# A change to a kernel

A Trainium2 kernel in Tile. Each change is traced through the code before it is run; then its result is given, and at the end why.

## The inputs

From the reference program:

~~~python
kernel_name = 'mk_conv_attn_hybrid_d4_conv_nchw96_3f3673'
~~~

The reference program's inputs, by name, type and shape:

~~~text
x: float32 [4, 96, 64, 64]
L0_conv_Win: float32 [192, 96]
L0_conv_conv_w: float32 [192, 1, 3, 3]
L0_conv_conv_b: float32 [192]
L0_conv_sel_w: float32 [4, 38, 192]
L0_conv_dt_w: float32 [4, 192, 6]
L0_conv_dt_b: float32 [4, 192]
L0_conv_A_logs: float32 [768, 16]
L0_conv_Ds: float32 [768]
L0_conv_ln_g: float32 [192]
L0_conv_ln_b: float32 [192]
L0_conv_Wout: float32 [96, 192]
L1_conv_w1: float32 [576, 96]
L1_conv_g1: float32 [576]
L1_conv_b1: float32 [576]
L1_conv_m1: float32 [576]
L1_conv_v1: float32 [576]
L1_conv_wd: float32 [576, 1, 3, 3]
L1_conv_gd: float32 [576]
L1_conv_bd: float32 [576]
L1_conv_md: float32 [576]
L1_conv_vd: float32 [576]
L1_conv_w2: float32 [96, 576]
L1_conv_g2: float32 [96]
L1_conv_b2: float32 [96]
L1_conv_m2: float32 [96]
L1_conv_v2: float32 [96]
L2_attn_w1: float32 [192, 96]
L2_attn_bn1_gamma: float32 [192]
L2_attn_bn1_beta: float32 [192]
L2_attn_bn1_mean: float32 [192]
L2_attn_bn1_var: float32 [192]
L2_attn_r: float32 [192, 192]
L2_attn_i: float32 [192, 192]
L2_attn_rb: float32 [192]
L2_attn_ib: float32 [192]
L2_attn_w2: float32 [96, 192]
L2_attn_bn2_gamma: float32 [96]
L2_attn_bn2_beta: float32 [96]
L2_attn_bn2_mean: float32 [96]
L2_attn_bn2_var: float32 [96]
L2_ffn_W1: float32 [384, 96]
L2_ffn_b1: float32 [384]
L2_ffn_W2: float32 [96, 384]
L2_ffn_b2: float32 [96]
L3_attn_Wqkv: float32 [96, 288]
L3_attn_bqkv: float32 [288]
L3_attn_Wff: float32 [96, 96]
L3_attn_bff: float32 [96]
L3_ffn_W1: float32 [384, 96]
L3_ffn_b1: float32 [384]
L3_ffn_W2: float32 [96, 384]
L3_ffn_b2: float32 [96]
~~~

## The kernel

This version passes the check below. Parts that the changes do not touch are left out, as marked.

~~~python
# ... lines 1 to 4 stand in the diff
from concourse import mybir
from concourse._compat import with_exitstack
F32 = mybir.dt.float32
F16 = mybir.dt.float16
F8 = mybir.dt.float8e5
AF = mybir.ActivationFunctionType
ALU = mybir.AluOpType
AX = mybir.AxisListType
PSUM = bass.MemoryType.PSUM
B, C, H, W = 4, 96, 64, 64
L = H * W
K, NS, R, DI = 4, 16, 6, 192
# ... lines 17 to 19 left out
CH = 512
NCH = L // CH
RPC = CH // W
NTOK = L // 128
NI, NJ = DI // 32, NS // 4
ROWB = 256
KORDER = (0, 1, 3, 2)
SCAN = {"rep_d": 3, "rep_g": 3, "rep_BC": 5, "db": 3, "hc": 5}
POOL_C = (1, 3, 6, 8, 10)
# ... lines 29 to 36 stand in the diff
COLS = [
    ("convb_a", 1), ("convb_b", 1), ("ds_a", 4), ("ds_b", 4), ("one", 1),
    ("lng_a", 1), ("lng_b", 1), ("lnb_a", 1), ("lnb_b", 1),
    ("gd", 5), ("bd", 5), ("md", 5), ("vd", 5),
    ("g2", 1), ("b2", 1), ("m2", 1), ("v2", 1),
    ("bn2_g", 1), ("bn2_b", 1), ("bn2_m", 1), ("bn2_v", 1),
    ("f2_b1", 3), ("f2_b2", 1), ("f3_b1", 3), ("f3_b2", 1), ("bff", 1),
]
PREP = [("alog", 96), ("wd", 6 * NG)]
ROWS = [
    ("convw", 9 * DI), ("g1", HID), ("b1", HID), ("m1", HID), ("v1", HID), ("g2", C), ("v2", C),
    ("bn1_g", DI), ("bn1_b", DI), ("bn1_m", DI), ("bn1_v", DI), ("bn2_g", C), ("bn2_v", C),
    ("rd", DI), ("id", DI),
]
CST = [
    ("ident", 128), ("two", 128), ("cen_a", ROWB), ("cen_b", ROWB), ("stack", 32), ("diag", 32), ("grp", C), ("mean_a", C), ("mean_b", C),
    ("cen", 128), ("mean", 128), ("r1", 128), ("r2", 128), ("mask", C),
]
def _offsets(fields):
    at, out = 0, {}
    for name, n in fields:
        out[name] = slice(at, at + n)
# ... lines 59 to 65 left out
def hybrid_kernel(ctx: ExitStack, tc: tile.TileContext, a: dict):
    pe, ac, dv = ((lambda us, banks=0, ind=False, e=e: (e, us, banks, ind)) for e in ("pe", "act", "dve"))
    wait = lambda n: ("wait", n, 0, False)
    nc = tc.nc
    mm = nc.tensor.matmul
    act = nc.scalar.activation
    load = nc.sync.dma_start
# ... lines 73 to 79 left out
    alone = []
# ... lines 81 to 83 left out
    def bank(tag="mm", turn=True):
        if alone and tag == "mm" and turn:
            tag = turns(alone)
        if tag == "mm":
            held_banks[0] += 1
        return psum.tile([128, CH], F32, name=f"ps_{tag}", tag=tag, bufs=BANKS[tag])
    held_banks, freed = [0], [0]
    def free(n=1):
        held_banks[0] -= n
# ... lines 93 to 97 left out
    def const(name, rows=slice(0, 128)):
        return cst[rows, CS[name]]
    def col(name, i=0, rows=slice(0, 128)):
        at = COL[name].start + i
# ... lines 102 to 123 left out
    def big(name):
        return bp.tile([128, 6144], F32, name=name, tag="big", bufs=2)
# ... lines 126 to 128 left out
    def tmp(name, shape=(128, CH), dtype=F32):
        if alone and dtype == F32:
            tag = turns(spare)
            if tag in SCAN:
                return pair(tag)[:, 0, : shape[1]]
        return bp.tile(list(shape), dtype, name=name, tag="tmp", bufs=TMP)
    def arrival(name):
        return bp.tile([128, CH], F32, name=name, tag="in", bufs=IN)
    def images(name, shape, zero=None, sets=2):
# ... lines 138 to 147 left out
    d_y = [images(f"y{k}_", [NCH, 256, CH]) for k in range(K)]
    d_yt = images("yt_", [NCH, DI, CH])
    d_skip = images("skip_", [NCH, DI, CH], sets=B)
    d_x1 = images("x1_", [128, H + 2, W + 2], lambda t: store(t, a["padded"]))
# ... lines 152 to 154 left out
    def split(t):
        return t.rearrange("p (a b) -> p a b", a=RPC)
# ... lines 157 to 167 left out
    skips = small.tile([128, 2, 128], F32, name="skips")
    w1 = small.tile([128, HID], F32, name="w1")
# ... lines 170 to 186 left out
    def scratch(t):
        at = 0
        def take(parts, *shape):
# ... lines 190 to 195 left out
    def first_weights():
        take = scratch(big("weights"))
# ... lines 198 to 204 left out
        nc.vector.tensor_copy(ident16, const("ident", slice(0, C))[:, :C])
# ... lines 206 to 213 left out
        nc.vector.tensor_scalar(skips[:, 0], const("ident"), ds_a, None, ALU.mult)
        nc.vector.tensor_scalar(skips[:, 1], const("two"), ds_b, None, ALU.mult)
    def later_weights():
        for t, n in ((w1, "w1_t"), (w2, "w2_t"), (wkv, "wkv"), (wq, "wq_t"), (wff, "wff"), (wa2, "wa2_t")):
            load(t, a[n])
        take = scratch(big("weights"))
# ... lines 220 to 225 left out
        yield wait(4)
# ... lines 227 to 235 left out
        for wc, lo in ((wc_a, 0), (wc_b, 128)):
# ... lines 237 to 261 left out
        take = scratch(big("weights"))
# ... lines 263 to 271 left out
        for at in (0, 1):
            load(rib[64 * at : 64 * at + 1], a["rib"][at : at + 1])
        yield wait(4)
        n = 2 * NG
        dg = take(128, n, 32)
        for part in range(3):
# ... lines 278 to 283 left out
            yield wait(1)
            store(diags[:, n * part : n * part + n, :], dg)
            yield wait(2)
# ... lines 287 to 302 left out
        for at in (0, 1):
            nc.vector.tensor_scalar(rib[64 * at : 64 * at + 1], rib[64 * at : 64 * at + 1], 64.0, None, ALU.mult)
        take = scratch(big("weights"))
        floats = []
        for n in ("f2", "f3"):
            w1f, w2f = take(128, FF), take(128, 3, C)
            load(w1f, a[f"{n}_w1_t"])
            load(w2f, a[f"{n}_w2_t"])
            floats.append((w1f, w2f))
        yield wait(3)
        for n, (w1f, w2f), (wq1, wq2, bq) in zip(("f2", "f3"), floats, ffn):
            yield dv(1.5)
# ... lines 315 to 322 left out
    def later(out, t):
        to_store.append((out, t))
    def flush():
        while to_store:
            store(*to_store.pop(0))
    def ahead(n, first, items):
        items, got = list(items), []
        for i, item in enumerate(items):
# ... lines 331 to 336 stand in the diff
        load(t, a["x"][b][:, chunk(c)])
        return t
    def arriving(b):
        return ahead(2, lambda c: fetch_image(b, c, arrival), range(NCH))
    def group_norm(b, chunks):
        st = tmp("st")[:C, : NCH * nc.vector.BN_STATS_DIM].rearrange("p (c s) -> p c s", c=NCH)
        for c, t in chunks:
            if c == 0:
                yield wait(2)
            yield dv(0.7)
            nc.vector.bn_stats(st[:, c, :], t)
        mv = bp.tile([C, 2], F32, name="gn_mv", bufs=1)
        yield dv(0.2)
        nc.vector.bn_aggr(mv, st.rearrange("p c s -> p (c s)"))
        grp = const("grp", slice(0, C))
        gm = norms_of[b] = small.tile([C, 4], F32, name=f"gn{b}")
        yield pe(0.3, 1)
        p = bank()
        mm(p[:C, 0:1], lhsT=grp, rhs=mv[:, 0:1], start=True, stop=True)
        yield dv(0.4)
        nc.vector.tensor_copy(gm[:, 0:1], p[:C, 0:1])
        free()
        nc.vector.tensor_sub(gm[:, 1:2], mv[:, 0:1], gm[:, 0:1])
        nc.vector.scalar_tensor_tensor(gm[:, 1:2], gm[:, 1:2], gm[:, 1:2], mv[:, 1:2], ALU.mult, ALU.add)
        yield pe(0.3, 1)
        p = bank()
# ... lines 363 to 368 left out
    def normalised(b, chunks, there):
        for c, t in chunks:
            if c == 0 and b > 0:
                yield wait(2)
# ... lines 373 to 376 left out
    def input_conv(b, u, c, there, done):
        while not there.issuperset(range(min(c + 3, NCH))):
            yield wait(1)
# ... lines 380 to 383 left out
        for e in (0, 1):
# ... lines 385 to 389 left out
            yield ac(0.6)
            act(ua[:, chunk(c + e)], p, AF.Identity, bias=col("convb_a"))
            free()
        for t in range(9):
            yield pe(0.9, int(t == 0), True)
            if t == 0:
                p = bank()
            for e in (0, 1):
                mm(p[64 * e : 64 * e + 64], lhsT=taps[:, t, 128:DI], rhs=window(t, c + e), start=t == 0, stop=t == 8)
        for e in (0, 1):
            for dup in (0, 64):
                yield ac(0.6)
                act(ub[dup : dup + 64, chunk(c + e)], p[64 * e : 64 * e + 64], AF.Identity,
                    bias=col("convb_b", rows=slice(64 * e, 64 * e + 64)))
        free()
        yield ac(4.8)
        with tc.high_priority():
            cs = slice(c * CH, (c + 2) * CH)
            act(ua[:, cs], ua[:, cs], AF.Silu)
            last = act(ub[:, cs], ub[:, cs], AF.Silu)
            with tc.issue_after(last.ins) if clock[0] < 0 else nullcontext():
                nc.scalar.preload_act_table_set("natural_log_exp_and_others")
        for e in (c, c + 1):
            later(d_skip[b][e][:128], ua[:, chunk(e)])
            later(d_skip[b][e][128:], ub[:64, chunk(e)])
# ... lines 415 to 422 stand in the diff
        mm(p, lhsT=sel[:, o, 0, :], rhs=view(ua, o, c), start=True, stop=False)
        mm(p, lhsT=sel[:, o, 1, :], rhs=view(ub, o, c), start=False, stop=True)
        yield ac(0.7)
        xd = tmp("xd")
        act(xd, p, AF.Identity, bias=col("one"))
        free()
        for e in (0, 1):
            later(d_bc[o + 2 * e][i][c], xd[64 * e : 64 * e + 2 * NS])
        for part in range(3):
            yield pe(0.9, 1, part > 0)
            p = bank()
            if part < 2:
                mm(p, lhsT=dtw[:, o + 2 * part, 0:128], rhs=xd, start=True, stop=True)
                at = [(slice(0, 128), o + 2 * part, slice(0, 128))]
            else:
                for e in (0, 1):
                    mm(p[64 * e : 64 * e + 64], lhsT=dtw[:, o + 2 * e, 128:DI], rhs=xd, start=True, stop=True)
                at = [(slice(64 * e, 64 * e + 64), o + 2 * e, slice(128, DI)) for e in (0, 1)]
            yield ac(0.65)
            z = tmp("z")
            act(z, p, AF.Abs)
            yield ac(0.65)
            act(z, z, AF.Exp, scale=-1.0)
            yield ac(0.65)
            act(z, z, AF.Ln, bias=1.0)
            yield dv(0.7)
            nc.vector.scalar_tensor_tensor(p, p, 0.0, z, ALU.max, ALU.add)
            yield dv(0.85)
            g = tmp("g")
# ... lines 452 to 458 stand in the diff
                later(d_delta[k][i][c][ch], z[rows])
        traced[b].add((o, c))
    def turn(b):
        im = b % 2
        while scanned[b] < 3 * NCH:
            yield wait(1)
        parts = [big("ya"), big("yb")]
        for lo in (0, 128):
# ... lines 467 to 529 stand in the diff
    def output_norm(b, c, x, y):
        im = b % 2
        q = []
        for lo in (0, 128):
            yield pe(1.8, 1, lo > 0)
            p = bank()
            mm(p, lhsT=const("cen_a")[:, lo : lo + 128], rhs=y[0], start=True, stop=False)
            mm(p, lhsT=const("cen_b")[:, lo : lo + 128], rhs=y[1], start=False, stop=True)
            yield ac(0.7)
            s = tmp("sq")
            act(s, p, AF.Square)
            free()
            q.append(s)
        yield pe(1.8, 1)
        v = bank()
        mm(v[:C], lhsT=const("mean_a"), rhs=q[0], start=True, stop=False)
        mm(v[:C], lhsT=const("mean_b"), rhs=q[1], start=False, stop=True)
        yield ac(1.3)
        r = q[0]
        rsqrt(r[:C], v[:C])
        free()
        yield pe(1.8, 1, True)
        po = bank()
        mm(po[:C], lhsT=wc_a, rhs=y[0], start=True, stop=False)
        mm(po[:C], lhsT=wc_b, rhs=y[1], start=False, stop=True)
        yield dv(0.7)
        nc.vector.tensor_mul(po[:C], r[:C], po[:C])
        yield dv(0.75)
        nc.vector.scalar_tensor_tensor(x[:C], po[:C], wout_bias, x[:C], ALU.add, ALU.add)
        free()
# ... lines 560 to 568 stand in the diff
            ring = held["h"][:, : 8 * 8 * (W + 2)].rearrange("p (s r w) -> p s r w", s=8, r=8)
            held["wd"] = held["w"][:, : 6 * NG * 32].rearrange("p (g o x m) -> p g o x m", g=NG, o=2, x=3)
            held["ring"] = ring
            at = [(held["h"], 8 * 8 * (W + 2) + n * CH) for n in range(3)]
            at += [(held["w"], 6 * NG * 32 + 18 * (W + 2) + n * CH) for n in range(2)]
            held["spare"] = [t[:, lo : lo + CH] for t, lo in at]
# ... lines 575 to 620 stand in the diff
                po = bank()
                for q in range(NQ):
                    if q == NQ - 1:
                        yield pe(1.8)
                    mm(po[:C], lhsT=w2[:, q, :], rhs=h2[2 * q + out], start=q == 0, stop=False)
                mm(po[:C], lhsT=w2[:, NQ + out, :], rhs=h2[2 * NQ], start=False, stop=True)
                for half in (0, 1):
                    yield dv(0.6)
                    nc.vector.scalar_tensor_tensor(
                        o[half].rearrange("p (r o w) -> p r o w", o=2, w=W)[:C, :, out, :],
                        split(po[:C])[:, 4 * half : 4 * half + 4, :], t2,
# ... lines 632 to 645 stand in the diff
            for _ in range(NCH):
                while not to_norm:
# ... lines 648 to 654 stand in the diff
        mm(p, lhsT=const("cen", slice(0, x.shape[0])), rhs=x, start=True, stop=True)
        yield ac(0.7)
        r = tmp("r")
        act(r, p, AF.Square)
        yield pe(0.9, 1)
        v = bank()
        mm(v, lhsT=const("mean"), rhs=r, start=True, stop=True)
        yield ac(1.3)
        rsqrt(r, v)
        free()
        yield dv(0.85)
        if out.dtype == F8:
            nc.vector.tensor_tensor(out, r, p, ALU.mult, saturate=False)
        else:
            nc.vector.tensor_mul(out, split(r[:rows]), split(p[:rows]))
        free()
    def feed_forward(x, weights):
        wq1, wq2, bq = weights
        xq = tmp("xq", (128, CH), F8)
        yield from layer_norm(x[:C], xq)
        hq = tmp("hq", (128, 3, CH), F8)
        for m in range(3):
            yield pe(0.5, 1, m > 0)
            p = bank()
            mm(p, lhsT=wq1[:, m * 128 : (m + 1) * 128], rhs=xq, start=True, stop=True)
            yield ac(0.65)
# ... lines 681 to 685 left out
            yield ac(0.65)
            nc.scalar.activation(hq[:, m, :], acc, AF.Copy, saturate=False)
        yield pe(1.4, 1)
        p = bank()
        for m in range(3):
            mm(p[:C], lhsT=wq2[:, m, :], rhs=hq[:, m, :], start=m == 0, stop=m == 2)
        yield ac(0.65)
        acc = tmp("acc16", (128, CH), F16)
        nc.scalar.copy(acc[:C], p[:C])
        free()
        yield ac(0.65)
        act(acc[:C], acc[:C], AF.Identity, bias=bq[:C, 3:4])
        yield pe(1.4, 1)
        p = bank()
        mm(p[:C], lhsT=ident16, rhs=acc[:C], start=True, stop=False)
        mm(p[:C], lhsT=const("ident", slice(0, C))[:, :C], rhs=x[:C], start=False, stop=True)
        yield ac(0.65)
        nc.scalar.copy(x[:C], p[:C])
        free()
    def load_x(src, c):
        x = arrival("xc")
        load(x[:C], src[:C, chunk(c)])
        return x
    def spectral(b, hh):
        im = b % 2
# ... lines 711 to 787 stand in the diff
    halves_of = {}
    def layers_2_and_3(b):
        im = b % 2
        small_sums = {}
        def layer_2(c):
            x, first = load_x(d_x2[im], c), load_x(d_half[im], c)
            yield wait(3)
            yield pe(2.7, 1)
            p = bank()
            mm(p[:C], lhsT=wa2[:C, 0, :], rhs=first[:C], start=True, stop=False)
            mm(p[:C], lhsT=wa2[:, 1, :], rhs=halves_of[b][:, chunk(c)], start=False, stop=False)
            mm(p[:C], lhsT=const("ident", slice(0, C))[:, :C], rhs=x[:C], start=False, stop=True)
            yield ac(0.65)
            act(x[:C], p[:C], AF.Identity, bias=ta2)
            free()
            yield from feed_forward(x, ffn[0])
            later(d_x4[im][:C, chunk(c)], x[:C])
            yield from layer_norm(x[:C], xn_rows(c, C), C)
            kv = [tmp("kv"), tmp("kv")]
            for half, t in enumerate(kv):
                yield pe(0.9, 1, half > 0)
                p = bank()
# ... lines 810 to 818 left out
            for n in range(4):
                of = kv[n // 2][:, 2 * C * (n % 2) : 2 * C * (n % 2) + 2 * C]
# ... lines 821 to 828 left out
        def product():
            vk = small_sums["vk"]
            yield dv(0.2)
            nc.vector.tensor_mul(vk, vk, const("mask", slice(0, C)))
            yield pe(0.3, 1)
            p = bank()
            mm(p[:C, :C], lhsT=vk, rhs=wff, start=True, stop=True)
            yield dv(0.2)
            m1 = tmp("m1")[:C, :C]
            nc.vector.tensor_copy(m1, p[:C, :C])
            free()
            yield pe(0.3, 1)
            p = bank()
            mm(p[: C + 1, :C], lhsT=wq, rhs=m1, start=True, stop=True)
            yield dv(0.2)
            nc.vector.tensor_copy(m2[: C + 1], p[: C + 1, :C])
            free()
        def layer_3(c):
            x = load_x(d_x4[im], c)
            yield wait(3)
            yield pe(1.8, 1)
            p = bank()
            mm(p[:C], lhsT=m2, rhs=xn_rows(c), start=True, stop=False)
            mm(p[:C], lhsT=const("ident", slice(0, C))[:, :C], rhs=x[:C], start=False, stop=True)
            yield ac(0.65)
            act(x[:C], p[:C], AF.Identity, bias=col("bff", rows=slice(0, C)))
            free()
            yield from feed_forward(x, ffn[1])
            later(a["out"][b][:, chunk(c)], x[:C])
        return [
            Stage("spectral", 1, spectral(b, 0)),
# ... lines 860 to 866 stand in the diff
        def memory():
            u.extend([big("ua")[:, :L], big("ub")[:, :L]])
            if b > 0:
                yield from normalised(b, arriving(b), there)
                return
            chunks = [(c, fetch_image(b, c, tmp)) for c in range(NCH)]
            load(cst[:, CS["grp"]], a["cst"][:, CS["grp"]])
            load(cols, a["cols"])
            first_weights()
            yield from group_norm(b, chunks)
            yield from normalised(b, chunks, there)
        streams = [memory()]
        for c in range(0, NCH, 2):
            streams.append(input_conv(b, u, c, there, done))
            for e in (c, c + 1):
                streams.append(scan_inputs(b, u, 0, e, done))
        streams += [scan_inputs(b, u, 1, c, done) for c in range(NCH)]
        return [Stage("front", 3, *streams)]
    PASSES = ((0, 1), (2,))
# ... lines 886 to 892 stand in the diff
        out += middle(0) + layers_2_and_3(0) + front(3)
        for b in (1, 2):
            out += middle(b) + layers_2_and_3(b)
        return out
    def scans(stages):
        steps = []
        for b in range(B):
            for k in KORDER:
                for n in range(NCH):
                    steps.append({"b": b, "k": k, "c": NCH - 1 - n if k >= 2 else n, "n": n, "BC": {}, "d": {}, "g": {}})
        units = []
        for number, step in enumerate(steps):
            step["at"] = number % (K * NCH)
            u = 0
            for which, chans in enumerate(PASSES):
                for j in range(NJ):
                    for i in chans:
                        units.append({"step": step, "number": number, "u": u, "j": j, "i": i, "pass": which,
                                      "pool": u in POOL_C})
                        u += 1
        def load_states(step, j):
            t = pair("rep_BC")
            of = d_bc[step["k"]][step["b"] % 3][step["c"], 8 * j : 8 * j + 8].rearrange("(s e) l -> s (e l)", e=2)
            load(t.rearrange("p e l -> p (e l)"), of.unsqueeze(0).to_broadcast([32, 4, 2 * CH]))
            step["BC"][j] = t
        def load_channels(step, i, name):
            t = pair(f"rep_{name}")
            of = (d_delta if name == "d" else d_du)[step["k"]][step["b"] % 3][step["c"], 64 * i : 64 * i + 64]
# ... lines 921 to 929 left out
        def fetch(step, what):
            for name, i in what:
                if name == "BC":
                    load_states(step, i)
                else:
                    load_channels(step, i, name)
        both = lambda t: t.unsqueeze(1).to_broadcast([128, 2, CH])
        def inputs(x):
            x["db"] = pair("db")
            nc.gpsimd.tensor_mul(x["db"], x["step"]["g"][x["i"]], both(x["step"]["BC"][x["j"]][:, 0]))
        def decays(x, last):
            x["da"] = []
            for e in (0, 1):
                if last is not None:
                    keep(last, e)
                av = (x["step"]["k"] * NI + 2 * x["i"] + e) * NJ + x["j"]
                x["da"].append(bank("da"))
                act(x["da"][e], x["step"]["d"][x["i"]][:, e], AF.Exp, scale=aneg[:, av : av + 1])
        def states(x):
            step, u = x["step"], x["u"]
            order = slice(None, None, -1) if step["k"] >= 2 else slice(None)
            x["hc"] = pair("hc")
            x["h"] = [x["hc"][:, e] for e in (0, 1)] if x["pool"] else x["da"]
            for e in (0, 1):
                start = 0.0 if step["n"] == 0 else steps[x["number"] - 1]["last"][:, 2 * u + e : 2 * u + e + 1]
                nc.vector.tensor_tensor_scan(
                    x["h"][e][:, order], x["da"][e][:, order], x["db"][:, e, order], start, ALU.mult, ALU.add
                )
                if not x["pool"]:
                    x["made"] = nc.vector.tensor_mul(x["hc"][:, e], x["h"][e], x["step"]["BC"][x["j"]][:, 1])
        def keep(x, e):
            step, u = x["step"], x["u"]
            if step["n"] < NCH - 1:
                if "last" not in step:
                    step["last"] = sp.tile([128, NI * NJ], F32, name="state")
                end = 0 if step["k"] >= 2 else CH - 1
# ... lines 966 to 979 stand in the diff
            if first:
                step["y"] = bank("y")
            y = step["y"]
            made = None
            for m in (1, 0):
                x = group[m]
                for e in (1, 0):
                    q = 2 * m + e
                    done = mm(y[32 * q : 32 * q + 32], lhsT=const("stack"), rhs=x["hc"][:, e],
                              start=first or (x["pass"] == 0 and x["j"] == 0), stop=last or (x["pass"] == 0 and x["j"] == NJ - 1))
                    if made is None:
                        made = group[0]["made"]
                        tc.add_manual_dep(done.ins, made.ins.name, mybir.DependencyInfo(
                            mybir.DependencyClass.Sync, mybir.DependencyReason.DATA), reason="sums")
            if last:
                yt = sp.tile([128, CH], F32, name="yt")
                nc.scalar.copy(yt, y)
                to = d_y[step["k"]][step["b"] % 2][step["c"]]
                for m in (0, 1):
                    at = 128 * group[0]["pass"] + 64 * m
                    later(to[at : at + 64].rearrange("(p e) l -> e p l", e=2), yt[64 * m : 64 * m + 64])
                if group[0]["pass"] == 1:
# ... lines 1002 to 1007 left out
        for what in LOADS.values():
            fetch(steps[0], what)
        inputs(units[0])
        inputs(units[1])
        decays(units[0], None)
        for slot in range(len(units) + 6):
            clock[0] = slot
            x = units[slot] if slot < len(units) else None
            flush()
            if x is not None:
                if x["u"] == 0:
                    last = len(units) - NCH * PC
                    if slot < last:
                        rate = max(RATE, sum(s.work for s in stages if s not in behind) / (last - slot))
                    else:
                        rate = sum(s.work for s in stages) / (len(units) - slot)
                    if x["number"] > 0:
                        fetch(x["step"], LOADS[PC])
                if x["number"] + 1 < len(steps) and x["u"] in LOADS:
# ... lines 1027 to 1039 stand in the diff
                sums(group)
            for e, (us, most) in SHARE.items():
                room[e] = min(room[e] + us, most)
            tensor[0] = 0.0
            held_banks[0] -= freed[0]
            freed[0] = 0
            owed = min(owed + rate, 8.0)
            while owed > 0.0:
                did = advance(stages)
                if did is None:
# ... lines 1050 to 1052 left out
    clock, tensor = [-1], [0.0]
    room = {e: most for e, (_, most) in SHARE.items()}
    class Stage:
        def __init__(self, name, width, *streams):
            self.name, self.width, self.waiting = name, width, list(streams)
            self.work = WORK[name]
            self.active = []
        def fill(self):
            if to_store:
                return True
            while self.waiting and len(self.active) < self.width:
                stream = {"steps": self.waiting.pop(0), "was": "wait", "at": clock[0]}
                stream["next"] = next(stream["steps"], None)
                if stream["next"] is not None:
                    self.active.append(stream)
            return bool(self.active)
        def step(self, stream):
            engine, us, _, _ = stream["next"]
            stream["was"], stream["next"] = engine, next(stream["steps"], None)
            stream["at"] = clock[0]
            if stream["next"] is None:
                self.active.remove(stream)
            if engine == "wait":
                return 0.0
            self.work = max(self.work - us, 0.0)
            return us
    def fits(stream):
# ... lines 1080 to 1087 stand in the diff
        while stages and not stages[0].fill():
            stages.pop(0)
        if stages:
            banks_left = BANKS["mm"] - held_banks[0]
            for stream in stages[0].active:
                engine, us, banks, _ = stream["next"]
                if banks and banks > banks_left:
                    banks_left = 0
                elif fits(stream):
                    if engine != "wait":
                        room[engine] -= us
                    if engine == "pe":
                        tensor[0] += us
                    return stages[0].step(stream)
        return None
    def force(stages):
        while not stages[0].fill():
            stages.pop(0)
        active = stages[0].active
        flush()
        for n, stream in enumerate(active):
            if not stream["next"][2] or clock[0] < 0 or alone or held_banks[0] + stream["next"][2] <= BANKS["mm"]:
                active.append(active.pop(n))
                stages[0].step(stream)
# ... lines 1112 to 1126 left out
def _constants():
# ... lines 1128 to 1138 left out
    r1 = np.block([[c, -s], [s, c]])
    r2 = np.block([[c, s], [-s, c]])
# ... lines 1141 to 1143 left out
    cst = pack(CS, NCS, {
        "ident": np.eye(128), "two": np.tile(np.eye(64, 128), (2, 1)), "cen_a": wide[:128], "cen_b": wide[128:],
# ... lines 1146 to 1153 left out
    etab = np.concatenate([np.concatenate([c, -s], 2), np.concatenate([s, c], 2)], 0)
    gtab = np.concatenate([c, -s], 0)
# ... lines 1156 to 1165 left out
    def rows128(x, first=0):
# ... lines 1167 to 1210 left out
        at = 64 * (k // 2)
# ... lines 1212 to 1249 left out
~~~

## The check

Each version is built for the chip and then run in the instruction-level simulator with its race detector on. The run must end, and the outputs must be finite and agree with the reference within bounds. A version can fail by a data race, a semaphore race, a deadlock, NaN or inf, wrong values, a read of memory that it has not written, or a refusal by the build. The simulator fills memory that was never written with NaN and refuses most reads of bytes that still belong to an earlier tile. Tile gives a tile its slot at its first write; tiles of one tag take their slots in the order in which the code first writes them, while other ready work may be reordered; a deadlock over slots is found when the kernel is built.

## Change 1, to the kernel above

~~~diff
--- before.py
+++ after.py
@@ -1,4 +1,5 @@
 from contextlib import ExitStack, nullcontext
+from itertools import chain
 import numpy as np
 import concourse.bass as bass
 import concourse.tile as tile
@@ -29,8 +30,8 @@
 TMP, IN = 10, 5
 PC = NI * NJ // 2
 PAIRS = K * NCH * PC
-WORK = {"weights": 47.0, "turn": 40.0, "front": 417.0, "conv": 468.0,
-        "spectral": 111.2, "layer_2": 231.0, "product": 1.2, "layer_3": 153.6}
+WORK = {"weights": 47.0, "turn": 70.0, "front": 417.0, "conv": 447.0,
+        "spectral": 111.2, "layer_2": 231.0, "product": 1.2, "layer_3": 153.6, "layer_3_turn": 223.6}
 RATE = 6.0
 SHARE = {"pe": (3.0, 3.2), "act": (2.4, 3.0), "dve": (1.2, 1.7)}
 NQ, NG, NPAIR = 4, HID // 32, H // 2
@@ -331,6 +332,22 @@
             while len(got) < min(i + 1 + n, len(items)):
                 got.append(first(items[len(got)]))
             yield item, got[i]
+    def in_turn(items, make, matmuls, take, evict, depth=2):
+        made = []
+        def oldest():
+            p, item, at = made.pop(0)
+            yield take[:3] + (at,)
+            evict(p, item)
+            free()
+        for n, item in enumerate(items):
+            yield make[:3] + (n > 0,)
+            p = bank()
+            matmuls(p, item)
+            made.append((p, item, clock[0]))
+            if len(made) == depth:
+                yield from oldest()
+        while made:
+            yield from oldest()
     norms_of = [None] * B
     def fetch_image(b, c, new):
         t = new("x")[:C]
@@ -415,8 +432,10 @@
             done.add(e)
     def scan_inputs(b, u, o, c, done):
         i = b % 3
-        while not done.issuperset([c] if o == 0 else range(NCH)):
-            yield wait(1)
+        if not done.issuperset([c] if o == 0 else range(NCH)):
+            while not done.issuperset([c] if o == 0 else range(NCH)):
+                yield wait(1)
+            yield wait(2)
         ua, ub = u
         yield pe(1.8, 1)
         p = bank()
@@ -452,7 +471,7 @@
             nc.vector.tensor_mul(split(g), split(p), view(ub if part == 2 else ua, o, c))
             for rows, k, ch in at:
                 later(d_du[k][i][c][ch], g[rows])
-            yield ac(0.6, 0, True)
+            yield ac(0.6)
             nc.scalar.copy(z, p)
             free()
             for rows, k, ch in at:
@@ -467,63 +486,63 @@
             for t, k in zip(parts, (1, 3)):
                 load(t[:, :L].rearrange("p (c l) -> p c l", c=NCH),
                      d_y[k][im][:, lo : lo + 128, :].rearrange("c p l -> p c l"))
-            yield wait(10)
-            m, weights = (128, const("ident")) if lo == 0 else (64, const("two")[:, :64])
-            for c in reversed(range(NCH)):
-                yield pe(1.9, 1, True)
-                p = bank()[:m]
+            def fetch(c):
+                y, u = arrival("ypart"), arrival("ypart")
+                load(y, d_y[0][im][c, lo : lo + 128])
+                load(u[: min(128, DI - lo)], d_skip[b][c, lo : min(lo + 128, DI)])
+                return y, u
+            whole = lo == 0
+            m, add = (128, const("ident")) if whole else (64, const("two")[:, :64])
+            skip = skips[:, 0] if whole else skips[:64, 1, :64]
+            def added(p, of):
+                c, (y, u) = of
+                p = p[:m]
                 for n, t in enumerate(parts):
                     rhs = t[:, :L].rearrange("p (w h) -> p h w", h=H)[:, c * RPC : (c + 1) * RPC, :]
-                    mm(split(p), lhsT=weights, rhs=rhs, start=n == 0, stop=n == 1)
-                yield ac(0.6)
+                    mm(split(p), lhsT=add, rhs=rhs, start=n == 0, stop=False)
+                mm(p, lhsT=add, rhs=y, start=False, stop=False)
+                mm(p, lhsT=skip, rhs=u[: skip.shape[0]], start=False, stop=True)
+            def stored(p, of):
                 s = tmp("yrow")[:m]
-                nc.scalar.copy(s, p)
-                free()
-                later(d_yt[im][c][lo : lo + m], s)
+                nc.scalar.copy(s, p[:m])
+                later(d_yt[im][of[0]][lo : lo + m], s)
+            chunks = ahead(1, fetch, reversed(range(NCH)))
+            first = next(chunks)
+            yield wait(10)
+            yield from in_turn(chain([first], chunks), pe(3.8, 1), added, ac(0.6), stored)
             yield wait(2)
     def scan_outputs(b, done):
-        parts = lambda c: [of[c] for of in (d_skip[b], d_yt[b % 2], d_y[0][b % 2], d_y[2][b % 2])]
         there = lambda c: scanned[b] >= 4 * NCH - c
-        def fetch(*of):
-            s = arrival("ypart")
-            at = 0
-            for x in of:
-                load(s[at : at + x.shape[0]], x)
-                at += x.shape[0]
-            return s
+        def fetch(c):
+            out = []
+            for of in (d_yt[b % 2][c], d_y[2][b % 2][c]):
+                for part in (of[:128], of[128:]):
+                    s = arrival("ypart")
+                    load(s[: part.shape[0]], part)
+                    out.append(s[: part.shape[0]])
+            return out[0], out[2], out[1], out[3]
         coming = None
         for c in reversed(range(NCH)):
             while not there(c):
                 yield wait(1)
             if coming is None:
-                coming = [fetch(of[:128]) for of in parts(c)]
+                coming = fetch(c)
                 yield wait(3)
-            whole, coming = coming, None
-            yield pe(1.8, 1)
-            p = bank()
-            for n in range(4):
-                if n == 2:
-                    yield pe(1.8)
-                mm(p, lhsT=const("ident") if n else skips[:, 0], rhs=whole[n], start=n == 0, stop=n == 3)
-            yield ac(0.6)
-            y = [tmp("yrow")]
-            nc.scalar.copy(y[0], p)
-            free()
-            skip, yt, y0, y2 = parts(c)
-            stacked = [fetch(skip[128:], yt[128:]), fetch(y0[128:]), fetch(y2[128:])]
-            yield wait(2)
-            yield pe(2.7, 1)
-            p = bank()
-            for n, s in enumerate(stacked):
-                mm(p, lhsT=const("two") if n else skips[:, 1], rhs=s, start=n == 0, stop=n == 2)
-            yield ac(0.6)
-            y.append(tmp("yrow"))
-            nc.scalar.copy(y[1], p)
-            free()
+            parts, coming = coming, None
+            y = []
+            for name, of in (("ident", parts[:2]), ("two", parts[2:])):
+                yield pe(1.8, 1, name == "two")
+                p = bank()
+                for n, s in enumerate(of):
+                    mm(p, lhsT=const(name, slice(0, s.shape[0])), rhs=s, start=n == 0, stop=n == 1)
+                yield ac(0.6)
+                y.append(tmp("yrow"))
+                nc.scalar.copy(y[-1], p)
+                free()
             x = tmp("xc")
             load(x[:C], a["x"][b][:, chunk(c)])
             if c > 0 and there(c - 1):
-                coming = [fetch(of[:128]) for of in parts(c - 1)]
+                coming = fetch(c - 1)
             yield from output_norm(b, c, x, y)
             yield wait(1)
             done.add(c)
@@ -560,9 +579,8 @@
         later(d_x1[im][:C, 1 + c * RPC : 1 + (c + 1) * RPC, 1 : W + 1], split(x[:C]))
     def conv_block(b):
         im = b % 2
-        held = {}
+        held = {"read": 0}
         quads = [list(range(q, min(q + 4, NG))) for q in range(0, NG, 4)]
-        slot = 0
         def memory():
             held["w"], held["h"] = big("wd"), big("h1")
             load(held["w"][:, : 6 * NG * 32].rearrange("p (g m) -> p g m", m=32), diags)
@@ -575,46 +593,52 @@
             yield dv(0.3)
             for edge in (0, W + 1):
                 nc.vector.memset(ring[:, :, :, edge : edge + 1], 0.0)
-        def hidden(xin, g, ready):
-            nonlocal slot
-            yield pe(0.9, 1, True)
-            p = bank()
-            for r in range(4):
-                mm(p[32 * r : 32 * r + 32], lhsT=w1[:, 32 * g : 32 * g + 32], rhs=xin[:, r : r + 15 : 2, 1 : W + 1],
-                   start=True, stop=True)
-            yield ac(0.6)
-            h = held["ring"][:, slot % 8]
-            slot += 1
-            act(h[:, :, 1 : W + 1], split(p), AF.Relu)
-            free()
-            ready.append(h)
+        def expansions():
+            yield from memory()
+            for c in reversed(range(NCH // 2)):
+                while max(2 * c - 1, 0) not in done or held.get("xin") is not None:
+                    yield wait(1)
+                at = 6 * NG * 32
+                xin = held["w"][:, at : at + 18 * (W + 2)].rearrange("p (r w) -> p r w", r=18)
+                load(xin, d_x1[im][:, 16 * c : 16 * c + 18, :])
+                held["xin"] = xin
+                yield wait(3)
+                for g in range(NG):
+                    while len(ready) - held["read"] == 8:
+                        yield wait(1)
+                    yield pe(0.9, 1, True)
+                    p = bank()
+                    for n in range(4):
+                        mm(p[32 * n : 32 * n + 32], lhsT=w1[:, 32 * g : 32 * g + 32], rhs=xin[:, n : n + 15 : 2, 1 : W + 1],
+                           start=True, stop=True)
+                    yield ac(0.6)
+                    h = held["ring"][:, len(ready) % 8]
+                    act(h[:, :, 1 : W + 1], split(p), AF.Relu)
+                    free()
+                    ready.append((h, clock[0]))
         def rows(c):
-            at = 6 * NG * 32
-            xin = held["w"][:, at : at + 18 * (W + 2)].rearrange("p (r w) -> p r w", r=18)
-            load(xin, d_x1[im][:, 16 * c : 16 * c + 18, :])
-            yield wait(3)
-            h2, ready = [], []
-            for g in quads[0]:
-                yield from hidden(xin, g, ready)
+            h2 = []
             for q, groups in enumerate(quads):
-                coming = list(quads[q + 1]) if q + 1 < len(quads) else []
-                here, ready = ready, []
-                for out in ((0, 1) if len(groups) == 4 else (0,)):
+                first = held["read"]
+                while len(ready) < first + len(groups) or (ready[first + len(groups) - 1][1] == clock[0] and not alone):
+                    yield wait(1)
+                xin, here = held["xin"], [h for h, _ in ready[first : first + len(groups)]]
+                outs = (0, 1) if len(groups) == 4 else (0,)
+                for out in outs:
                     where = [(i, out) for i in range(4)] if len(groups) == 4 else [(i, o) for o in (0, 1) for i in (0, 1)]
-                    yield pe(2.7, 1, out > 0)
+                    yield pe(2.7, 1, True)
                     p = bank()
                     for dx in range(3):
                         for n, (i, o) in enumerate(where):
                             mm(p[32 * n : 32 * n + 32], lhsT=held["wd"][:, groups[i], o, dx, :],
                                rhs=here[i][:, :, dx : dx + W], start=dx == 0, stop=dx == 2)
+                    if out == outs[-1]:
+                        held["read"] += len(groups)
                     yield ac(0.8)
                     h = held["spare"][len(h2) // 2] if len(h2) % 2 == 0 else tmp("h2")
                     act(h, p, AF.Relu, bias=td[:, q : q + 1], scale=sd[:, q : q + 1])
                     free()
                     h2.append(h)
-                    for _ in range(2):
-                        if coming:
-                            yield from hidden(xin, coming.pop(0), ready)
             o = [tmp("o"), tmp("o")]
             for out in (0, 1):
                 yield pe(2.7, 1, out > 0)
@@ -632,14 +656,14 @@
                         xin[:C, 8 * half + 1 + out : 8 * half + 8 + out : 2, 1 : W + 1], ALU.add, ALU.add,
                     )
                 free()
+            held["xin"] = None
             for half in (0, 1):
                 later(d_x2[im][:C, chunk(2 * c + half)], o[half][:C])
                 to_norm.append((o[half], 2 * c + half))
-        done, to_norm = set(), []
+        done, to_norm, ready = set(), [], []
         def blocks():
-            yield from memory()
             for c in reversed(range(NCH // 2)):
-                while max(2 * c - 1, 0) not in done:
+                while held.get("xin") is None:
                     yield wait(1)
                 yield from rows(c)
         def norms():
@@ -648,7 +672,7 @@
                     yield wait(1)
                 x, c = to_norm.pop(0)
                 yield from layer_norm(x[:C], xn_rows(c, C), C)
-        return [Stage("conv", 3, norms(), scan_outputs(b, done), blocks())]
+        return [Stage("conv", 4, norms(), scan_outputs(b, done), blocks(), expansions())]
     def layer_norm(x, out, rows=128):
         yield pe(0.9, 1)
         p = bank()
@@ -711,77 +735,66 @@
         tok = xn.rearrange("p a b -> p b a")
         hs = slice(hh * C, (hh + 1) * C)
         d = big("d").rearrange("p (h n) -> p h n", h=C)
-        for g in range(16):
-            yield pe(0.7, 1, g > 0)
-            p = bank()
+        def times(p, g):
             for e in range(4):
                 for s in (0, 64):
                     mm(p[s : s + 64, e * C : (e + 1) * C], lhsT=tok[:, g * 4 + e, :], rhs=wa1[:, hs],
                        start=True, stop=True)
-            yield dv(0.8)
+        def diagonal(p, g):
             nc.vector.scalar_tensor_tensor(
                 d[:, :, g * 4 : g * 4 + 4].rearrange("p h n -> p n h"),
                 p[:, : 4 * C].rearrange("p (n h) -> p n h", n=4), 0.0,
                 rdid[:, hs].unsqueeze(1).to_broadcast([128, 4, C]), ALU.max, ALU.mult,
             )
-            free()
             if g == 0:
                 for at in (0, 64):
                     one = d[at : at + 1, :, 0]
                     nc.vector.tensor_add(one, one, rib[at : at + 1, hs])
-        z = big("z").rearrange("p (k h) -> p k h", k=64)
-        for g in range(C // 8):
-            yield pe(0.7, 1, g > 0)
-            p = bank()
-            for e in range(8):
-                for s in (0, 64):
-                    mm(p[s : s + 64, e * 64 : (e + 1) * 64], lhsT=d[:, g * 8 + e, :],
-                       rhs=const("r1")[:, s : s + 64], start=True, stop=True)
-            yield ac(1.1)
-            nc.scalar.copy(z[:, :, g * 8 : g * 8 + 8], p.rearrange("p (h k) -> p k h", h=8))
-            free()
+        yield from in_turn(range(16), pe(0.7, 1), times, dv(0.8), diagonal)
         def table(name, g, n):
             t = arrival("tab").rearrange("p (a b) -> p a b", a=n)
             load(t, a[name][:, g * n : g * n + n, :])
             return t
+        def transform(of, r):
+            def product(p, g):
+                for e in range(8):
+                    for s in (0, 64):
+                        mm(p[s : s + 64, e * 64 : (e + 1) * 64], lhsT=of[:, g * 8 + e, :],
+                           rhs=const(r)[:, s : s + 64], start=True, stop=True)
+            return product
+        tables = ahead(2, lambda g: table("etab", g, 4), range(16))
+        first = next(tables)
+        z = big("z").rearrange("p (k h) -> p k h", k=64)
+        yield from in_turn(
+            range(C // 8), pe(0.7, 1), transform(d, "r1"), ac(1.1),
+            lambda p, g: nc.scalar.copy(z[:, :, g * 8 : g * 8 + 8], p.rearrange("p (h k) -> p k h", h=8)))
         f = big("f").rearrange("p (h k) -> p h k", h=C)
-        for g, tab in ahead(2, lambda g: table("etab", g, 4), range(16)):
-            if g == 0:
-                yield wait(3)
-            yield pe(0.7, 1, True)
-            p = bank()
+        def twiddled(p, of):
+            g, tab = of
             for e in range(4):
                 mm(p[:, e * C : (e + 1) * C], lhsT=tab[:, e, :], rhs=z[:, g * 4 + e, :], start=True, stop=True)
-            yield ac(0.9)
-            act(f[:, :, g * 4 : g * 4 + 4].rearrange("p h k -> p k h"),
-                p[:, : 4 * C].rearrange("p (k h) -> p k h", k=4), AF.Relu)
-            free()
+        yield from in_turn(
+            chain([first], tables), pe(0.7, 1), twiddled, ac(0.9),
+            lambda p, of: act(f[:, :, of[0] * 4 : of[0] * 4 + 4].rearrange("p h k -> p k h"),
+                              p[:, : 4 * C].rearrange("p (k h) -> p k h", k=4), AF.Relu))
+        tables = ahead(2, lambda g: table("gtab", g, 8), range(8))
+        first = next(tables)
         v = big("v").rearrange("p (n h) -> p n h", n=64)
-        for g in range(C // 8):
-            yield pe(0.7, 1, g > 0)
-            p = bank()
-            for e in range(8):
-                for s in (0, 64):
-                    mm(p[s : s + 64, e * 64 : (e + 1) * 64], lhsT=f[:, g * 8 + e, :],
-                       rhs=const("r2")[:, s : s + 64], start=True, stop=True)
-            yield ac(1.1)
-            nc.scalar.copy(v[:, :, g * 8 : g * 8 + 8].rearrange("p n h -> p h n"),
-                           p.rearrange("p (h n) -> p h n", h=8))
-            free()
+        yield from in_turn(
+            range(C // 8), pe(0.7, 1), transform(f, "r2"), ac(1.1),
+            lambda p, g: nc.scalar.copy(v[:, :, g * 8 : g * 8 + 8].rearrange("p n h -> p h n"),
+                                        p.rearrange("p (h n) -> p h n", h=8)))
         yf = big("y")[:, :L]
         y = yf.rearrange("p (a b) -> p a b", a=64)
         load(yf[C:], a["zeros"][: 128 - C])
-        for g, tab in ahead(2, lambda g: table("gtab", g, 8), range(8)):
-            if g == 0:
-                yield wait(3)
-            yield pe(1.2, 1, True)
-            p = bank()
+        def back(p, of):
+            g, tab = of
             for e in range(8):
                 mm(p[:C, e * 64 : (e + 1) * 64], lhsT=v[:, g * 8 + e, :], rhs=tab[:, e, :], start=True, stop=True)
-            yield ac(1.1)
-            nc.scalar.copy(y[:C, :, g * 8 : g * 8 + 8].rearrange("p a b -> p b a"),
-                           p[:C].rearrange("p (b a) -> p b a", b=8))
-            free()
+        yield from in_turn(
+            chain([first], tables), pe(1.2, 1), back, ac(1.1),
+            lambda p, of: nc.scalar.copy(y[:C, :, of[0] * 8 : of[0] * 8 + 8].rearrange("p a b -> p b a"),
+                                         p[:C].rearrange("p (b a) -> p b a", b=8)))
         halves_of[b] = yf
         if hh == 0:
             later(d_half[im], yf[:C])
@@ -860,7 +873,8 @@
             Stage("spectral", 1, spectral(b, 1)),
             Stage("layer_2", 3, *(layer_2(c) for c in range(NCH))),
             Stage("product", 1, product()),
-            Stage("layer_3", 3, *(layer_3(c) for c in range(NCH))),
+            Stage("layer_3", 3, *(layer_3(c) for c in range(NCH))) if b not in (1, 2) else
+            Stage("layer_3_turn", 4, turn(b + 1), *(layer_3(c) for c in range(NCH))),
         ]
     def front(b):
         u, there, done = [], set(), set()
@@ -886,7 +900,7 @@
     scanned = [0] * B
     traced = [set() for _ in range(B)]
     def middle(b):
-        return [Stage("turn", 1, turn(b))] + conv_block(b)
+        return ([] if b >= 2 else [Stage("turn", 1, turn(b))]) + conv_block(b)
     def plan():
         stats = (group_norm(b, arriving(b)) for b in range(1, B))
         out = [Stage("weights", 2, later_weights(), *stats)] + front(1) + front(2)
@@ -966,14 +980,14 @@
                 to = step["last"][:, 2 * u : 2 * u + 2]
                 if not x["pool"]:
                     nc.scalar.copy(to[:, e : e + 1], x["h"][e][:, end : end + 1])
-                elif e == 1:
-                    nc.scalar.copy(to, x["hc"][:, :, end])
+                elif e == 0:
+                    nc.gpsimd.tensor_copy(to, x["hc"][:, :, end])
         def product(x):
             x["made"] = nc.gpsimd.tensor_mul(x["hc"], x["hc"], both(x["step"]["BC"][x["j"]][:, 1]))
         due = {}
         for at in range(1, len(units), 2):
             group = units[at - 1 : at + 1]
-            when = max(at - 1 + n + (3 if x["pool"] else 2) for n, x in enumerate(group))
+            when = at + 2
             due.setdefault(when, []).append(group)
         def sums(group):
             step, first, last = group[0]["step"], group[0]["j"] == 0, group[1]["j"] == NJ - 1
@@ -1027,13 +1041,13 @@
                     if x["u"] == 4:
                         need(steps[x["number"] + 1])
                     fetch(steps[x["number"] + 1], LOADS[x["u"]])
-            if slot + 2 < len(units):
-                inputs(units[slot + 2])
             if slot + 1 < len(units):
                 decays(units[slot + 1], units[slot - 1] if slot > 0 else None)
             if 0 < slot <= len(units):
                 if units[slot - 1]["pool"]:
                     product(units[slot - 1])
+            if slot + 2 < len(units):
+                inputs(units[slot + 2])
             if x is not None:
                 states(x)
             for group in due.get(slot, ()):
@@ -1080,8 +1094,11 @@
         engine, us, banks, ind = stream["next"]
         if engine == "wait":
             return clock[0] >= stream["at"] + us
-        if not (ind or stream["was"] in ("wait", engine) or stream["at"] < clock[0]):
-            if stream["was"] != "pe" or tensor[0] > 2.6:
+        was, at = stream["was"], stream["at"]
+        if type(ind) is int:
+            ind, was, at = False, "pe", ind
+        if not (ind or was in ("wait", engine) or at < clock[0]):
+            if (was, engine) != ("pe", "act") or tensor[0] > 1.9:
                 return False
         return room[engine] >= us / 2
     def advance(stages):
~~~

### Trace

1. The hunks in order.
   - `chain` import. WORK numbers change and `layer_3_turn` is added.
   - New `in_turn`: a bank pipeline of depth 2 on tag "mm".
   - `scan_inputs` gains `wait(2)`, and its copy `ac(0.6)` loses `ind`.
   - `turn` now also adds `d_y[0]` and the scaled `d_skip` into `d_yt`, with two "in" tiles per chunk.
   - `scan_outputs` sums only `d_yt` and `d_y[2]`, with four "in" tiles.
   - `conv_block` moves the expansion to its own stream, with an 8-slot ring and `held["read"]`.
   - `spectral` uses `in_turn` and early table loads.
   - Turn(2) and turn(3) join the layer_3 stage of b=1 and b=2.
   - `keep` copies on GpSimd, sums are due at `at + 2`, and `inputs` moves after `product`.
   - `fits` reads an int `ind`.

2. `in_turn` and `fits`. `make[:3] + (n > 0,)` ends in a bool and `take[:3] + (at,)` in an int clock. `type(ind) is int` is False for a bool, so each goes its own way. For 16 items, trip 0 makes p0 and trip 1 makes p1 then evicts p0. Trip 15 evicts p14, and the tail evicts p15. Every bank has one `free()`. `pe(3.8, 1)` needs room 1.9, and the cap is 3.2, so it can be met.

3. `turn`, lo=0. The sum is ident·y1ᵀ + ident·y3ᵀ with `start=n == 0, stop=False`, then ident·y0, then `skips[:, 0]`·u with `stop=True`. All write one bank over 128 rows. For lo=128, `const("two")[:, :64]` is eye(64) stacked twice. It folds the 128 rows of `d_y[0][im][c, 128:256]` into 64. The skip part uses `skips[:64, 1, :64]` and `u[:64]`, and rows 128..191 are exactly the 64 rows loaded. The old form applied `skips[:, 1]` to skip rows in partitions 0..63, so the scale is the same one. The closures over `lo` are used up before `lo` moves on.

4. Is `d_y[0]` there? `scanned[b] < 3 * NCH` holds the turn until 24 chunks are done. KORDER (0,1,3,2) puts k=0,1,3 in those 24, and `d_y[1]` and `d_y[3]` already rest on that gate.

5. `scan_outputs`. `out` is yt[:128], yt[128:], y2[:128], y2[128:], returned as 0, 2, 1, 3, so the pairs match. yt[128:] has 64 rows and `const("two", slice(0, 64))` is eye(64,128). All 128 output rows are written, with zeros in 64..127. Y0 and skip are counted once, in `d_yt`. Four live "in" tiles fit 5, and the next four are fetched only after both sums are traced.

6. `conv_block` ring. Does an expansion overwrite a slot still to be read? The loop stops at `len(ready) - held["read"] == 8`, and `read` rises only after the last `out` has traced its matmuls. Tile then orders the new ACT write after those reads. First quad: 4 needed, ring 8. The short last quad advances `read` by its own length, so the count continues. `xin` is reloaded only once `held["xin"] = None`, which follows the last residual add. `blocks` waits for non-None, so it cannot reuse the old one. Only `expansions` runs `memory()`, before any `xin` exists.

7. Banks of the four conv streams. Only `layer_norm` in `norms` holds one bank while asking for another. The others hold one bank and ask only for engine time, so they finish and free it.

8. `spectral`. `next(tables)` loads three tables, of 5 slots. Their reads come in order, and all etab reads are traced before gtab loads. In "big", f's first write follows the last read of d; v follows z; y follows f. Each `in_turn` drains before the next buffer is needed.

9. `layer_3_turn`. Can "in" deadlock? The turn holds four tiles over `wait(10)` and three layer_3 streams hold one each: 7 against 5. If x tiles queued behind the four while their matmuls preceded the turn's in tag "mm", a cycle could form. So timing matters. A batch of scans takes 4·8·12 = 384 slots. Turn(2) may start at slot 768+288 = 1056. Turn(1) opens at 672 and conv(1) ends shortly after 768. Spectral and layer_2 are about 453 us, roughly 90 to 110 slots at 5 us or so per slot, and layer_3 is about 30 more. That ends near 910. For b=2 the estimate is about 1290 against 1440. The turn's big tiles and fetches come after its `while scanned[b]` loop, so it runs alone by over 100 slots. The estimate is not exact, but the margin is wide.

10. Is turn(b+1) placed before its conv? `middle(2)` drops its turn and layers(1) has it; layers(2) holds turn(3). Big tiles: y is last read in layer_2, a finished stage, so both slots are free. `d_yt` has two sets, and conv(b) has ended before turn(b+1) writes.

11. `keep` on GpSimd. At e == 0 it copies `x["hc"][:, :, end]`, both halves. Must it precede the in-place `product`? In slot s, `decays(units[s+1], units[s-1])` comes before `product(units[s-1])`, and both scans were traced in slot s-1. SBUF to SBUF, [128,2], is legal, and each partition stays on its own Q7 core. The data dependence on VectorE's scan is one Tile tracks.

12. Sums at `at + 2`. Unit `at` has its states at slot `at` and, if pooled, its product at `at+1`. `group[0]["made"]` is set by slot `at`. "db" with three tiles: slots s, s+1, s+2; that of s+2 needs the scan of s-1, already traced. Moving `inputs` behind `product` adds no cycle, since that product needs no later db tile.

13. "tmp" in conv: h2 takes 4 of 9 from it, and o, yrow, xc, sq and the `r` of `layer_norm` share the rest as before. Peak demand in trace order may come near 10. The end phase, where `alone` rotates tags, lies partly in left-out lines (`turns`, `spare`, BANKS) and is not judged further.

14. Weighing: values, rows and orders agree on every printed line. The riskiest new access is the turn's "in" tiles beside layer_3. It is closed by `while scanned[b] < 3 * NCH` standing before the fetches, together with the slot estimate. A slot deadlock is the remaining fear; a pass is expected.

Verdict before the run: it passes the check (chance of passing: 77 in 100).

### Result

The version deadlocked.

~~~text
DeadlockException: Deadlock detected!
Tile xc_30625 (needed by I-30626, InstDMACopy from kernel.py::731) is waiting for a slot of tag 'in' of pool 'beside' (bufs=5); all of that tag's slots are held by xc_30623, ypart_30615, ypart_30616, ypart_30619, ypart_30620.
If the tiles on a line above must be live at the same time, raise bufs= for their tag or give some of them another tag.
  line 1263, in kernel: with tile.TileContext(nc) as tc:
~~~

## Trying a fix

Step 9 counts the clash but lets timing exclude it. The message shows ypart_30615, 30616, 30619, 30620 and xc_30623 in the five "in" slots, xc_30625 waiting. Consecutive numbers mean one fill: turn(b + 1) was already past its gate, and ahead(1, ...) fetched two pairs before two layer_3 loads; width 4 allows a third. The yparts are read only after wait(10), behind layer_3 matmuls in tag "mm", so no slot comes free. The change's layer_3_turn line joined these demands. Space must suffice whatever the pace: ahead(0, ...) holds two yparts, and width 3 leaves layer_3 two streams beside the turn. Raising IN rests on unseen space. The same slip threatens "mm": depth 2 keeps one bank while asking for another beside layer_norm; depth 1 does not.

~~~diff
--- before.py
+++ after.py
@@ -507,8 +507,8 @@
                 nc.scalar.copy(s, p[:m])
                 later(d_yt[im][of[0]][lo : lo + m], s)
-            chunks = ahead(1, fetch, reversed(range(NCH)))
+            chunks = ahead(0, fetch, reversed(range(NCH)))
             first = next(chunks)
             yield wait(10)
-            yield from in_turn(chain([first], chunks), pe(3.8, 1), added, ac(0.6), stored)
+            yield from in_turn(chain([first], chunks), pe(3.8, 1), added, ac(0.6), stored, 1)
             yield wait(2)
     def scan_outputs(b, done):
@@ -875,5 +875,5 @@
             Stage("product", 1, product()),
             Stage("layer_3", 3, *(layer_3(c) for c in range(NCH))) if b not in (1, 2) else
-            Stage("layer_3_turn", 4, turn(b + 1), *(layer_3(c) for c in range(NCH))),
+            Stage("layer_3_turn", 3, turn(b + 1), *(layer_3(c) for c in range(NCH))),
         ]
     def front(b):
~~~

The joined stage now holds at most two yparts and two x tiles, four of five "in" slots, and three x tiles once the turn ends, so the reported wait cannot form. The turn also asks for no bank while holding one. The risk is a second fault the first hid: bank or "tmp" order elsewhere, the moved inputs, or stages traced later than a left-out line expects. A pass is more likely than not. Chance of passing: 70 in 100.

The patched version passed the check.

The run confirms that the reported wait is gone under the check; the patched version was not run on a chip. It cures the fault but gives up overlap: the prefetch, one of two banks in flight in `turn`, and one `layer_3` stream. By count `ahead(0, ...)` alone fits, 2 + 3 = 5. Depth 1 and width 3 were not tested alone. The try's "mm" order and risk rest on left-out lines, `BANKS` among them.

## Why change 1 failed

The deciding rule is the one stated with the check: tiles of one tag are first written in the order in which the code writes them. A load traced behind full slots therefore needs a release that does not itself depend on that load.

The try shows this for the turn's tiles. The remaining "in" holder is a `layer_3` tile, released only after its store to `a["out"]`, which is traced after its feed-forward; that this lies behind the waiting load is likely, since the message prints only the slot side.

Before the change `turn` was always a stage of its own with width 1 and took no "in" tile, so `layer_3` had the five slots for its three streams.

On a chip. The build stops while the instructions are being ordered, so no program exists and nothing reaches a chip.

On a chip. The build stops while the instructions are being ordered, so no program exists and nothing reaches a chip.

The trace in hindsight. Step 9 went wrong. It counted "7 against 5" correctly and saw that a cycle could form, then closed the question with a slot estimate: the turn "runs alone by over 100 slots". That estimate assumed 5 us or so of work per slot and a conv(1) that "ends shortly after 768".

The printed code guarantees neither. `SHARE` adds up to 6.6 us per slot over three engines, `fits` refuses steps without room, and waits and bank limits hold streams back. `rate` is only what is owed.

The gate `while scanned[b] < 3 * NCH` sets only an earliest time. Nothing makes `layer_3` finish before it opens. If the stage starts late, the turn passes the gate in its first `next`, and since it is listed first its tiles precede the x tiles.

Step 14 repeated the error by calling the fear closed by that gate "together with the slot estimate". The doubts of step 13 about "tmp" and the end phase are not what the message reports. The patched version makes the counts fit whatever the pace is.

To carry over. When streams that load from one tag are merged into one stage, add up the tiles each holds across its waits and compare with `bufs`. Where the sum is larger, find a release that does not depend on the waiting load; a gate that sets only an earliest start does not keep them apart, and an estimate of pace does not either.
